# A change to a kernel

A Trainium2 kernel in raw Bass. Each change is traced through the code before it is run; then its result is given, and at the end why.

## The inputs

From the reference program:

~~~python
kernel_name = 'mk_xattn_seq_d2_seqx_r8_81db83'
~~~

The reference program's inputs, by name, type and shape:

~~~text
x: float32 [64, 64, 256]
ctx_2048: float32 [64, 64, 256]
mask_1x1xSxS2_fc1: float32 [1, 1, 64, 64]
mask_Bx1xSxS2_ff1: float32 [64, 1, 64, 64]
L0_xattn_ln1_s: float32 [256]
L0_xattn_ln1_b: float32 [256]
L0_xattn_w_qkv: float32 [256, 768]
L0_xattn_b_qkv: float32 [768]
L0_xattn_w_ao: float32 [256, 256]
L0_xattn_b_ao: float32 [256]
L0_xattn_ln2_s: float32 [256]
L0_xattn_ln2_b: float32 [256]
L0_xattn_w_q: float32 [256, 256]
L0_xattn_b_q: float32 [256]
L0_xattn_w_kv: float32 [256, 512]
L0_xattn_b_kv: float32 [512]
L0_xattn_w_co: float32 [256, 256]
L0_xattn_b_co: float32 [256]
L0_xattn_ln3_s: float32 [256]
L0_xattn_ln3_b: float32 [256]
L0_xattn_w1: float32 [256, 1024]
L0_xattn_b1: float32 [1024]
L0_xattn_w2: float32 [1024, 256]
L0_xattn_b2: float32 [256]
L1_xattn_ln1_w: float32 [256]
L1_xattn_ln1_b: float32 [256]
L1_xattn_ln2_w: float32 [256]
L1_xattn_ln2_b: float32 [256]
L1_xattn_maa_x: float32 [256]
L1_xattn_maa_w1: float32 [256, 160]
L1_xattn_maa_w2: float32 [5, 32, 256]
L1_xattn_maa_stack: float32 [1, 5, 256]
L1_xattn_time_decay: float32 [256]
L1_xattn_td_w1: float32 [256, 64]
L1_xattn_td_w2: float32 [64, 256]
L1_xattn_u: float32 [32, 8, 1]
L1_xattn_Wr: float32 [256, 256]
L1_xattn_Wk: float32 [256, 256]
L1_xattn_Wv: float32 [256, 256]
L1_xattn_Wg: float32 [256, 256]
L1_xattn_Wo: float32 [256, 256]
L1_xattn_gn_w: float32 [256]
L1_xattn_gn_b: float32 [256]
L1_xattn_ffn_maa_k: float32 [256]
L1_xattn_ffn_maa_r: float32 [256]
L1_xattn_Wfk: float32 [256, 256]
L1_xattn_Wfr: float32 [256, 256]
L1_xattn_Wfv: float32 [256, 256]
~~~

## The kernel

This version passes the check below. Parts that the changes do not touch are left out, as marked.

~~~python
import concourse.bass as bass
from concourse import mybir
from contextlib import ExitStack
import numpy as np
FP32 = mybir.dt.float32
ALU = mybir.AluOpType
ACT = mybir.ActivationFunctionType
AX = mybir.AxisListType
B, S, C = 64, 64, 256
P = 128
HALVES = C // P
TILES = B * S // P
BPT = P // S
NH, HD = 16, 16
PAIRS = NH // 2
F1 = 4 * C
EPS = 1e-5
MASKED = 10000.0
RH, RS = 32, 8
HPH = RH // HALVES
DM, DD, NMIX = 32, 64, 5
COLS = {}
for _name, _n in (("ln1_s", 2), ("ln1_b", 2), ("b_q_self", 2), ("b_k_self", 2), ("b_v_self", 2),
                  ("ln2_s", 2), ("ln2_b", 2), ("b_q_cross", 2), ("b_k_cross", 2), ("b_v_cross", 2),
                  ("ln3_s", 2), ("ln3_b", 2), ("b1", 8), ("r_ln1_w", 2), ("r_ln1_b", 2),
                  ("r_ln2_w", 2), ("r_ln2_b", 2), ("maa_x", 2), ("maa_stack", 2 * NMIX),
                  ("time_decay", 2), ("u", 2), ("gn_w", 2), ("gn_b", 2), ("ffn_maa_k", 2),
                  ("ffn_maa_r", 2)):
    COLS[_name] = (sum(n for _, n in COLS.values()), _n)
NCOLS = sum(n for _, n in COLS.values())
def ds(t, n):
    return bass.ds(t * n, n)
def later(n):
    return not isinstance(n, int) or n > 0
class Core:
    pass
def semaphores(nc, ctx, *names):
    return [ctx.enter_context(nc.semaphore(n)) for n in names]
def col(core, name, i):
    return core.cols[:, COLS[name][0] + i:COLS[name][0] + i + 1]
def norm_phase(core, name, *phases):
    nc = core.nc
    with ExitStack() as ctx:
        step, var_ready, std_ready = semaphores(nc, ctx, f"{name}_step", f"{name}_var_ready", f"{name}_std_ready")
        block = ctx.enter_context(nc.Block())
        st = core.stats[:, :].rearrange("p (t s) -> p t s", s=6)
        mean_even, m2_even, mean_odd, m2_odd = (st[:, :, i] for i in (1, 2, 4, 5))
        a, b, c = (core.norm_tmp[:, i, :] for i in range(3))
        if phases:
            @block.sync
            def _(sp):
                for phase in phases:
                    sp.wait_ge(core.loaded[phase], core.load_counts[phase])
        @block.vector
        def _(dve):
            nc.vector.tensor_tensor(a, m2_even, m2_odd, ALU.add)
            nc.vector.tensor_tensor(b, mean_even, mean_odd, ALU.subtract)
            nc.vector.tensor_tensor(core.neg_mean[:, :], mean_even, mean_odd, ALU.add).then_inc(step, 1)
            dve.wait_ge(step, 1)
            nc.vector.tensor_tensor(b, b, b, ALU.mult).then_inc(step, 1)
            dve.wait_ge(step, 2)
            nc.vector.tensor_scalar(b, b, 0.25, None, ALU.mult).then_inc(step, 1)
            dve.wait_ge(step, 3)
            nc.vector.scalar_tensor_tensor(out=c, in0=a, scalar=1.0 / C, in1=b, op0=ALU.mult,
                                           op1=ALU.add).then_inc(var_ready, 1)
            dve.wait_ge(std_ready, 1)
            nc.vector.reciprocal(core.rstd[:, :], a).then_inc(step, 1)
            dve.wait_ge(step, 4)
            nc.vector.scalar_tensor_tensor(out=core.neg_mean[:, :], in0=core.neg_mean[:, :], scalar=-0.5,
                                           in1=core.rstd[:, :], op0=ALU.mult, op1=ALU.mult)
        @block.scalar
# ... lines 72 to 78 stand in the diff
    bias_rows = [(core.rows[:, n, :], dram["rows"][n:n + 1, :].partition_broadcast(P)) for n in range(3)]
    core.loads = {
        "tables": [(core.cols[:, :], dram["cols"]), (core.ident[:, :], dram["ident"]),
                   (core.parity[:, :, :], dram["parity"]), (core.self_mask[:, :], dram["self_mask"])],
        "qkv": [whole["w_qkv"]],
        "self": [*bias_rows, whole["w_ao"]],
        "cross": [(core.cross_mask[:, :], dram["cross_mask"]), whole["w_q"], whole["w_kv"], whole["w_co"]],
        "gelu": [whole["w1"], whole["w2"]],
        "recurrent": [(core.head_sum[:, :, :], dram["head_sum"]),
                      (core.maa_w2a[:, :], dram["maa_w2"][0:P, :]), (core.state_rows[:, :, :, :], dram["state_rows"]),
                      (core.state0[:, :, :], dram["state0"]),
                      *[(core.maa_w2b[c * DD:c * DD + DM, c, :], dram["maa_w2"][P:P + DM, :]) for c in range(CH)],
                      *[(core.td_w2[c * DD:(c + 1) * DD, c, :], dram["td_w2"]) for c in range(CH)],
                      *[whole[name] for name in SECOND_WEIGHTS]],
    }
    core.load_counts = {phase: 16 * len(group) for phase, group in core.loads.items()}
def attention_phase(core):
    nc = core.nc
    LN_S, LN_B = ("ln1_s", "ln2_s"), ("ln1_b", "ln2_b")
    B_K, B_V = ("b_k_self", "b_k_cross"), ("b_v_self", "b_v_cross")
    WQ = ((core.w["w_qkv"], 0), (core.w["w_q"], 0))
    WK = ((core.w["w_qkv"], C), (core.w["w_kv"], 0))
    WV = ((core.w["w_qkv"], 2 * C), (core.w["w_kv"], C))
# ... lines 102 to 109 stand in the diff
            return ctx.enter_context(nc.sbuf_tensor(f"att_{name}", shape, FP32))
        xn = sb("xn", [P, 2, C])
        lnT = sb("lnT", [P, 2, HALVES, 2 * P])
        qT = sb("qT", [P, HALVES, P])
        k_heads = sb("k_heads", [P, HALVES, 2, P])
        values = core.values
        z = sb("z", [P, 2, HALVES, PAIRS * S])
        probs = sb("probs", [P, 2, PAIRS, P])
        zT = sb("zT", [P, PAIRS, P])
        row_max = sb("row_max", [P, 2, NH])
        recip = sb("recip", [P, NH])
        heads = sb("heads", [P, C])
        headsT = sb("headsT", [P, HALVES, P])
        encT = sb("encT", [P, 2, HALVES, 2 * P])
        KV = (lnT, encT)
        score_banks = core.banks[0:4]
        scores = core.psum[:, 0:4 * 512].rearrange("p (g n) -> p g n", n=512)
        proj, tr = core.banks[0], core.banks[1]
        qh = core.banks[4]
        out_banks = core.banks[5:7]
        outs = core.psum[:, 5 * 512:7 * 512].rearrange("p (e n) -> p e n", n=512)[:, :, 0:PAIRS * 32].rearrange(
            "p e (r d) -> p e r d", d=32)
        vv, kk = core.banks[7][:, 0:C], core.banks[7][:, C:2 * C]
        names = ("xn_ready xnT_ready ln_ready q_ready k_ready q_copied k_copied v_ready v_copied scores_ready masked biased "
                 "max_ready shifted probs_ready probsT_ready probsT_copied out_ready recip_ready heads_ready "
                 "headsT_ready headsT_copied proj_ready x_ready bias_added enc_loaded q_bias_set masks_set zeroed eps_set "
                 "stats_ready norm_step var_ready logged rstd_ready norm_ready").split()
        (xn_ready, xnT_ready, ln_ready, q_ready, k_ready, q_copied, k_copied, v_ready, v_copied, scores_ready, masked, biased,
         max_ready, shifted, probs_ready, probsT_ready, probsT_copied, out_ready, recip_ready, heads_ready,
         headsT_ready, headsT_copied, proj_ready, x_ready, bias_added, enc_loaded, q_bias_set, masks_set, zeroed, eps_set,
         stats_ready, norm_step, var_ready, logged, rstd_ready,
         norm_ready) = semaphores(nc, ctx, *(f"att_{s}" for s in names))
        x_loaded = semaphores(nc, ctx, *(f"x_part{i}_loaded" for i in range(len(X_PARTS))))
        block = ctx.enter_context(nc.Block())
        def there(k, t):
# ... lines 145 to 151 stand in the diff
            return not isinstance(t, int)
# ... lines 153 to 162 stand in the diff
                    body(1, 4 * i + (3 + j), (3 + j) % 4)
            for n in range(ALL - 5, ALL + 1):
                body(*divmod(n, TILES), n % 4)
        @block.sync
        def _(sp):
            def load(t, u):
                if later(t - 1):
                    sp.wait_ge(v_ready, TILES + t - 1)
                    sp.nop(nofuse=True)
                if later(t):
                    sp.wait_ge(enc_loaded, 32 * t)
                    sp.nop(nofuse=True)
# ... lines 175 to 187 stand in the diff
                load(2 * i, 0)
                load(2 * i + 1, 1)
        @block.gpsimd
        def _(pool):
            def add_bias(k, t):
                pool.wait_ge(xn_ready, k * TILES + t + 1)
                pool.nop(nofuse=True)
                xt = core.x[:, ds(t, C)]
                nc.gpsimd.tensor_tensor(xt, xt, core.rows[:, k, :], ALU.add).then_inc(bias_added, 1)
            def add_mask(k, t, u, half):
                bias = core.cross_bias[:, ds(t, S)] if k else core.self_bias[:, :]
                if k and not looped(t) and t == 0 and half == 0:
                    pool.wait_ge(masks_set, 2)
                pool.wait_ge(masked, HALVES * (k * TILES + t) + half + 1)
                if k:
                    pool.nop(nofuse=True)
                zs = z[:, u % 2, half, :].rearrange("p (h k) -> p h k", k=S)
                nc.gpsimd.tensor_tensor(zs, zs, bias.unsqueeze(1).to_broadcast([P, PAIRS, S]),
                                        ALU.add).then_inc(biased, 1)
            def subtract_max(k, t, u, half):
                pool.wait_ge(max_ready, HALVES * (k * TILES + t) + half + 1)
                zs = z[:, u % 2, half, :].rearrange("p (h k) -> p h k", k=S)
                peak = row_max[:, u % 2, half * PAIRS:(half + 1) * PAIRS]
                nc.gpsimd.tensor_tensor(zs, zs, peak.unsqueeze(2).to_broadcast([P, PAIRS, S]),
                                        ALU.subtract).then_inc(shifted, 1)
            def body(k, t, u):
                if there(*on(k, t, 4)):
                    add_bias(*on(k, t, 4))
                if there(*on(k, t, 2)):
                    for half in range(HALVES):
                        add_mask(*on(k, t, 2), u + 2, half)
                    for half in range(HALVES):
                        subtract_max(*on(k, t, 2), u + 2, half)
            nc.gpsimd.memset(core.eps[:, :], EPS).then_inc(eps_set, 1)
            nc.gpsimd.memset(core.values[:, :, :, :, :], 1.0).then_inc(core.ones_set, 1)
            nc.gpsimd.memset(core.maa_w2b[:, :, :], 0.0).then_inc(zeroed, 1)
            nc.gpsimd.memset(core.td_w2[:, :, :], 0.0).then_inc(zeroed, 1)
            pool.wait_ge(core.loaded["self"], core.load_counts["self"])
            pool.wait_ge(masks_set, 1)
            pool.nop(nofuse=True)
            periods(pool, body)
        @block.tensor
        def _(pe):
            def score(k, t):
                n = k * TILES + t
                pe.wait_ge(q_copied, n + 1)
                pe.wait_ge(k_copied, n + 1)
                if later(n):
                    pe.wait_ge(masked, HALVES * n)
                if later(n - 3):
                    pe.wait_ge(x_ready, n - 3)
                pe.wait_ge(ln_ready, n + 2 if there(*on(k, t, 1)) else ALL)
                for half in range(HALVES):
                    for g in range(4):
                        rows = slice(32 * g, 32 * (g + 1))
                        for b in range(BPT):
                            cols = slice(b * S, (b + 1) * S)
                            last = nc.tensor.matmul(
                                score_banks[g][cols, half * P:(half + 1) * P].rearrange("p (e k) -> p e k", e=2),
                                qT[rows, half, cols], k_heads[rows, half, :, cols], start=True, stop=True)
                last.then_inc(scores_ready, 1)
            def transpose_probs(k, t, u):
                n = k * TILES + t
                if later(n):
                    pe.wait_ge(heads_ready, n)
                for half in range(HALVES):
                    pe.wait_ge(probs_ready, HALVES * n + half + 1)
                    for j in range(4):
                        last = nc.tensor.transpose(out_banks[half][:, j * P:(j + 1) * P],
                                                   probs[:, u % 2, half * 4 + j, :], core.ident[:, :])
                    last.then_inc(probsT_ready, 1)
            def project_qk(k, t, u):
                n = k * TILES + t
                pe.wait_ge(ln_ready, n + 1)
                if n_is(n, 0):
                    pe.wait_ge(core.loaded["qkv"], core.load_counts["qkv"])
                if n_is(n, TILES):
                    pe.wait_ge(core.loaded["cross"], core.load_counts["cross"])
                if k:
                    pe.wait_ge(enc_loaded, 32 * t + 32)
# ... lines 268 to 271 left out
                for dst, (w, c0), src, done in ((kk, WK[k], KV[k], k_ready), (qh, WQ[k], lnT, q_ready)):
                    for half in range(HALVES):
                        for kb in range(HALVES):
                            last = nc.tensor.matmul(
                                dst[:, half * P:(half + 1) * P],
                                w[:, kb, c0 + half * P:c0 + (half + 1) * P], src[:, u % 2, kb, 0:P],
                                start=(kb == 0), stop=(kb == HALVES - 1))
                    last.then_inc(done, 1)
            def attend(k, t, u):
                n = k * TILES + t
                pe.wait_ge(v_copied, n + 1)
                pe.wait_ge(probsT_copied, HALVES * (n + 1))
                pe.nop(nofuse=True)
                for pair in range(PAIRS):
                    for e in range(2):
                        keys = slice(e * S, (e + 1) * S)
                        for b in range(BPT):
                            rows = slice(b * S, (b + 1) * S)
                            last = nc.tensor.matmul(out_banks[e ^ b][rows, pair * 32:pair * 32 + HD + 1], zT[keys, pair, rows],
                                                    values[keys, u, e ^ b, pair, :], start=True, stop=True)
                last.then_inc(out_ready, 1)
            def project_out(k, t):
                n = k * TILES + t
                pe.wait_ge(headsT_copied, n + 1)
                if n_is(n, 0):
                    pe.wait_ge(core.loaded["self"], core.load_counts["self"])
                pe.wait_ge(masked, HALVES * (n + 4) if there(*on(k, t, 3)) else HALVES * ALL)
                if not there(*on(k, t, 3)):
                    pe.wait_ge(x_ready, n)
                for kb in range(HALVES):
                    last = nc.tensor.matmul(proj[:, 0:C], headsT[:, kb, :], WO[k][:, kb, :],
                                            start=(kb == 0), stop=(kb == HALVES - 1))
                last.then_inc(proj_ready, 1)
            def transpose_in(k, t, u):
                n = k * TILES + t
                pe.wait_ge(xn_ready, n + 1)
                if later(n):
                    pe.wait_ge(ln_ready, n)
                if later(n - 1):
                    pe.wait_ge(masked, HALVES * (n - 1))
                for half in range(HALVES):
                    last = nc.tensor.transpose(tr[:, half * P:(half + 1) * P], xn[:, u % 2, half * P:(half + 1) * P],
                                               core.ident[:, :])
                last.then_inc(xnT_ready, 1)
            def transpose_heads(k, t):
                n = k * TILES + t
                pe.wait_ge(heads_ready, n + 1)
                pe.wait_ge(q_copied, n + 4 if there(*on(k, t, 3)) else ALL)
                for half in range(HALVES):
                    last = nc.tensor.transpose(qh[:, half * P:(half + 1) * P], heads[:, half * P:(half + 1) * P],
                                               core.ident[:, :])
                last.then_inc(headsT_ready, 1)
            def project_v(k, t, u):
                n = k * TILES + t
                wv, v0 = WV[k]
                pe.wait_ge(k_copied, n + 1)
                for e in range(2):
                    for kb in range(HALVES):
                        last = nc.tensor.matmul(
                            vv[:, e * P:(e + 1) * P].rearrange("p (r d) -> p r d", d=HD),
                            KV[k][:, u % 2, kb, e * S:e * S + P],
                            wv[:, kb, v0:v0 + C].rearrange("p (r e d) -> p r e d", e=2, d=HD)[:, :, e, :],
                            start=(kb == 0), stop=(kb == HALVES - 1))
                last.then_inc(v_ready, 1)
            def body(k, t, u):
                if there(*on(k, t, 2)):
                    score(*on(k, t, 2))
                if there(k, t):
                    transpose_probs(k, t, u)
                if there(*on(k, t, 3)):
                    project_qk(*on(k, t, 3), u + 3)
                if there(*on(k, t, 4)):
                    transpose_in(*on(k, t, 4), u + 4)
                if there(k, t):
                    attend(k, t, u)
                if there(*on(k, t, -1)):
                    project_out(*on(k, t, -1))
                if there(k, t):
                    transpose_heads(k, t)
                if there(*on(k, t, 3)):
                    project_v(*on(k, t, 3), u + 3)
            pe.wait_ge(core.loaded["tables"], core.load_counts["tables"])
            pe.wait_ge(core.ones_set, 1)
            periods(pe, body)
        @block.scalar
        def _(act):
# ... lines 358 to 365 stand in the diff
                nc.scalar.activation(core.rstd[:, part], core.norm_tmp[:, 0, part], ACT.Exp, scale=-0.5).then_inc(rstd_ready, 1)
            def normalise(k, t, u):
                n = k * TILES + t
                if later(n - 1):
                    act.wait_ge(xnT_ready, n - 1)
# ... lines 371 to 377 stand in the diff
                n = k * TILES + t
                act.wait_ge(xnT_ready, n + 1)
                if later(n - 1):
                    act.wait_ge(v_ready, n - 1)
                for half in range(HALVES):
                    last = nc.scalar.activation(lnT[:, u % 2, half, :].rearrange("p (n t) -> p n t", t=P),
                                                tr[:, half * P:(half + 1) * P].unsqueeze(1).to_broadcast([P, 2, P]),
                                                ACT.Identity, scale=col(core, LN_S[k], half), bias=col(core, LN_B[k], half))
                last.then_inc(ln_ready, 1)
            def copy_q(k, t):
                n = k * TILES + t
                act.wait_ge(q_ready, n + 1)
                if later(n):
                    act.wait_ge(scores_ready, n)
                for half in range(HALVES):
                    last = nc.scalar.activation(qT[:, half, :], qh[:, half * P:(half + 1) * P], ACT.Identity,
                                                scale=HD ** -0.5, bias=core.q_bias[:, k, half:half + 1])
                last.then_inc(q_copied, 1)
            def copy_values(k, t, u):
                n = k * TILES + t
                act.wait_ge(v_ready, n + 1)
                if later(n - 3):
                    act.wait_ge(out_ready, n - 3)
                nc.scalar.activation(values[:, u, :, :, 0:HD].rearrange("p b r d -> p (b r) d"),
                                     vv.rearrange("p (n d) -> p n d", d=HD), ACT.Copy).then_inc(v_copied, 1)
            def exps(k, t, u):
                n = k * TILES + t
                if later(n - 1):
                    act.wait_ge(probsT_ready, HALVES * (n - 1))
                for half in range(HALVES):
                    act.wait_ge(shifted, HALVES * n + half + 1)
                    nc.scalar.activation(probs[:, u % 2, half * 4:(half + 1) * 4, :].rearrange("p r k -> p (r k)"),
                                         z[:, u % 2, half, :], ACT.Exp).then_inc(probs_ready, 1)
            def copy_probs(k, t):
                n = k * TILES + t
                if later(n):
                    act.wait_ge(out_ready, n)
                for half in range(HALVES):
                    act.wait_ge(probsT_ready, HALVES * n + half + 1)
                    nc.scalar.activation(zT[:, half * 4:(half + 1) * 4, :].rearrange("p r q -> p (r q)"),
                                         out_banks[half], ACT.Copy).then_inc(probsT_copied, 1)
            def copy_heads(k, t):
                n = k * TILES + t
                act.wait_ge(headsT_ready, n + 1)
                if later(n):
                    act.wait_ge(proj_ready, n)
                for half in range(HALVES):
                    last = nc.scalar.activation(headsT[:, half, :], qh[:, half * P:(half + 1) * P], ACT.Identity,
                                                bias=col(core, B_V[k], half))
                last.then_inc(headsT_copied, 1)
            def body(k, t, u):
                if there(k, t):
                    copy_probs(k, t)
                if there(*on(k, t, 1)):
                    exps(*on(k, t, 1), u + 1)
                if there(*on(k, t, 3)):
                    copy_q(*on(k, t, 3))
                if there(*on(k, t, 4)):
                    copy_ln(*on(k, t, 4), u + 4)
                for i in range(2, len(LN_PARTS)):
                    if n_is(k * TILES + t, NORM_AT[i]):
                        invert_deviations(i)
                if there(*on(k, t, 5)):
                    normalise(*on(k, t, 5), u + 5)
                if there(k, t):
# ... lines 443 to 451 stand in the diff
            act.wait_ge(eps_set, 1)
            invert_deviations(0)
            invert_deviations(1)
            periods(act, body)
        @block.vector
        def _(dve):
            mean_even, m2_even, mean_odd, m2_odd = (
                core.stats[:, :].rearrange("p (t s) -> p t s", s=6)[:, :, i] for i in (1, 2, 4, 5))
            def load_stats(i):
                dve.wait_ge(x_loaded[i], 16)
                for t in range(starts[i], starts[i + 1]):
                    nc.vector.bn_stats(core.stats[:, t * 6:(t + 1) * 6],
                                       core.x[:, t * C:(t + 1) * C]).then_inc(stats_ready, 1)
            def variances(i):
                part = slice(*LN_PARTS[i])
                a, b, c = (core.norm_tmp[:, j, part] for j in range(3))
                dve.wait_ge(stats_ready, LN_PARTS[i][1] if i < SELF_NORMS else TILES + LN_PARTS[i][1])
                if i >= SELF_NORMS:
                    dve.wait_ge(xn_ready, LN_PARTS[i][1])
                    dve.wait_ge(norm_ready, i)
                nc.vector.tensor_tensor(a, m2_even[:, part], m2_odd[:, part], ALU.add)
                nc.vector.tensor_tensor(b, mean_even[:, part], mean_odd[:, part], ALU.subtract)
                nc.vector.tensor_tensor(core.neg_mean[:, part], mean_even[:, part], mean_odd[:, part],
                                        ALU.add).then_inc(norm_step, 1)
                dve.wait_ge(norm_step, 3 * i + 1)
                nc.vector.tensor_tensor(b, b, b, ALU.mult).then_inc(norm_step, 1)
                dve.wait_ge(norm_step, 3 * i + 2)
                nc.vector.tensor_scalar(b, b, 0.25, None, ALU.mult).then_inc(norm_step, 1)
                dve.wait_ge(norm_step, 3 * i + 3)
                nc.vector.scalar_tensor_tensor(out=c, in0=a, scalar=1.0 / C, in1=b, op0=ALU.mult,
                                               op1=ALU.add).then_inc(var_ready, 1)
            def shifts(i):
                part = slice(*LN_PARTS[i])
                dve.wait_ge(rstd_ready, i + 1)
                nc.vector.scalar_tensor_tensor(out=core.neg_mean[:, part], in0=core.neg_mean[:, part], scalar=-0.5,
                                               in1=core.rstd[:, part], op0=ALU.mult, op1=ALU.mult).then_inc(norm_ready, 1)
            def apply_mask(k, t, u):
                n = k * TILES + t
                mask = core.cross_mask[:, ds(t, S)] if k else core.self_mask[:, :]
                dve.wait_ge(scores_ready, n + 1)
                if later(n - 1):
                    dve.wait_ge(probs_ready, HALVES * (n - 1))
                for half in range(HALVES):
                    nc.vector.tensor_tensor(
                        z[:, u % 2, half, :].rearrange("p (g e k) -> p g e k", g=4, e=2),
                        scores[:, :, half * P:(half + 1) * P].rearrange("p g (e k) -> p g e k", e=2),
                        mask.unsqueeze(1).unsqueeze(1).to_broadcast([P, 4, 2, S]), ALU.mult).then_inc(masked, 1)
            def find_max(k, t, u, half):
                dve.wait_ge(biased, HALVES * (k * TILES + t) + half + 1)
                nc.vector.tensor_reduce(out=row_max[:, u % 2, half * PAIRS:(half + 1) * PAIRS],
                                        in_=z[:, u % 2, half, :].rearrange("p (h k) -> p h k", k=S),
                                        op=ALU.max, axis=AX.X).then_inc(max_ready, 1)
            def pad_keys(k, t):
                n = k * TILES + t
                dve.wait_ge(k_ready, n + 1)
                if later(n):
                    dve.wait_ge(scores_ready, n)
                for half in range(HALVES):
                    last = nc.vector.scalar_tensor_tensor(
                        out=k_heads[:, half, :, :].rearrange("p e (b t) -> p e b t", t=S),
                        in0=kk[:, half * P:(half + 1) * P].unsqueeze(1).to_broadcast([P, 2, P]).rearrange(
                            "p e (b t) -> p e b t", t=S),
                        scalar=col(core, B_K[k], half),
                        in1=core.parity[:, :, :].unsqueeze(3).to_broadcast([P, 2, BPT, S]), op0=ALU.add, op1=ALU.mult)
                last.then_inc(k_copied, 1)
            def divide(k, t):
                n = k * TILES + t
                dve.wait_ge(out_ready, n + 1)
                nc.vector.reciprocal(recip[:, :].rearrange("p (e r) -> p e r", e=2),
                                     outs[:, :, :, HD]).then_inc(recip_ready, 1)
                dve.wait_ge(recip_ready, n + 1)
                if later(n):
                    dve.wait_ge(headsT_ready, n)
                nc.vector.tensor_tensor(
                    heads[:, :].rearrange("p (r e d) -> p e r d", e=2, d=HD), outs[:, :, :, 0:HD],
                    recip[:, :].rearrange("p (e r) -> p e r", e=2).unsqueeze(3).to_broadcast([P, 2, PAIRS, HD]),
                    ALU.mult).then_inc(heads_ready, 1)
            def add_residual(k, t):
                n = k * TILES + t
                xt = core.x[:, ds(t, C)]
                dve.wait_ge(proj_ready, n + 1)
                dve.wait_ge(bias_added, n + 1)
                nc.vector.tensor_tensor(xt, proj[:, 0:C], xt, ALU.add).then_inc(x_ready, 1)
                dve.wait_ge(x_ready, n + 1)
                nc.vector.bn_stats(core.stats[:, ds(t, 6)], xt).then_inc(stats_ready, 1)
            def cross_masks():
                dve.wait_ge(core.loaded["cross"], core.load_counts["cross"])
                nc.vector.tensor_scalar(core.cross_bias[:, :], core.cross_mask[:, :], -1.0, MASKED, ALU.add,
# ... lines 540 to 557 stand in the diff
                if there(k, t):
# ... lines 559 to 568 stand in the diff
            for k, kind in enumerate(("self", "cross")):
                b_q = COLS[f"b_q_{kind}"][0]
                last = nc.vector.tensor_scalar_mul(core.q_bias[:, k, :], core.cols[:, b_q:b_q + 2], HD ** -0.5)
            last.then_inc(q_bias_set, 1)
            nc.vector.tensor_scalar(core.self_bias[:, :], core.self_mask[:, :], -1.0, MASKED, ALU.add,
                                    ALU.mult).then_inc(masks_set, 1)
            shifts(0)
            load_stats(1)
            variances(1)
            shifts(1)
            periods(dve, body)
MIX = (1, 2, 0, 3, 4)
NW, NV, NK, NR, NG = range(NMIX)
CH = 2
RT = CH * P
RB = RT // S
RUNS = B * S // RT
JG = 2
GROUPS_R = HALVES * RS // JG
JQ = P // RH
PER_SUM = JQ // JG
PAIRS_J = RS // JG
LAST_USE = [max(n for n in range(GROUPS_R) if n // PER_SUM // HALVES * JQ + n % PER_SUM * JG == JG * pair)
            for pair in range(PAIRS_J)]
POOL_SUM = 1
SUMS = GROUPS_R * JG // JQ
HIDDEN = F1 // P
UPS = HIDDEN // 2
def group(n):
    q, part = divmod(n, PER_SUM)
    return q % HALVES, q // HALVES * JQ + part * JG
def late_phase(core):
    nc = core.nc
    w = core.w
    with ExitStack() as ctx:
        def sb(name, shape):
            return ctx.enter_context(nc.sbuf_tensor(f"late_{name}", shape, FP32))
        gxn = sb("gxn", [P, CH, C])
        glnT = sb("glnT", [P, HALVES, RT])
        hT = sb("hT", [P, HIDDEN, RT])
        run_stats = sb("run_stats", [P, CH, 6])
        moments = sb("moments", [P, 2 * CH + CH * RH])
        log_var = sb("log_var", [P, CH + CH * RH])
        rstd = sb("rstd", [P, CH + CH * RH])
        neg_mean = sb("neg_mean", [P, CH])
        shift = sb("shift", [P, CH])
        xn = sb("xn", [P, CH, C])
        xa = sb("xa", [P, HALVES, RB, S + 1])
        sx = sb("sx", [P, HALVES, RB, S])
        xin = sb("xin", [P, HALVES, RT])
        mixer_a = sb("mixer_a", [P, RT])
        mixer_b = sb("mixer_b", [P, P])
        mixed = sb("mixed", [P, 2, HALVES, RT])
        xm = sb("xm", [P, 2, HALVES, RT])
        decay_in = sb("decay_in", [P, P])
        decay_exp = sb("decay_exp", [P, HALVES * RB, S])
        gate_tanh = sb("gate_tanh", [P, HALVES * RT])
        gates = sb("gates", [P, 2, HALVES * RT])
        kT = sb("kT", [P, 2, HALVES, RB, S])
        rT = sb("rT", [P, 2, HALVES, RT])
        v = sb("v", [P, 2, CH, C])
        v_rep = sb("v_rep", [P, CH, RS, C])
        wT = sb("wT", [P, 2, HALVES, JG, RB, S])
        bonus = sb("bonus", [P, HALVES, RT])
        u_sum = sb("u_sum", [P, HALVES, RH])
        bonus_v = sb("bonus_v", [P, 2, CH * C])
        st = sb("st", [P, GROUPS_R, JG, RB, S])
        o = sb("o", [P, HALVES * RT])
        centred = sb("centred", [P, CH * C])
        squares = sb("squares", [P, CH * C])
        mean = sb("mean", [P, CH * RH])
        on = sb("on", [P, CH * C])
        onT = sb("onT", [P, HALVES * RT])
        yT = sb("yT", [P, HALVES * RT])
        small, even, odd, proj, o_bank, mlp = core.banks[0:6]
        v_banks = core.banks[6:8]
        names = ("gxn_ready gxnT_ready gln_ready up_ready gelu_ready down_ready mlp_bias mlp_x run_stats_ready moments_ready "
                 "logged rstd_ready shift_ready "
                 "xn_ready xnT_ready xa_ready u_ready sx_ready xin_ready mixer_ready mixer_tanh mix_ready mixed_ready "
                 "xm_ready decay_ready decay_tanh proj_ready copied gate_ready gate_done decay_expd w_ready "
# ... lines 649 to 651 left out
        sem = dict(zip(names, semaphores(nc, ctx, *(f"late_{n}" for n in names))))
        (gxn_ready, gxnT_ready, gln_ready, up_ready, gelu_ready, down_ready, mlp_bias, mlp_x, run_stats_ready, moments_ready,
         logged, rstd_ready, shift_ready,
         xn_ready, xnT_ready, xa_ready, u_ready, sx_ready, xin_ready, mixer_ready, mixer_tanh, mix_ready, mixed_ready,
# ... lines 656 to 664 left out
        def bodies(eng, body):
            for s in range(-3, 4):
                body(s, s % 2)
            with eng.Fori(2, (RUNS - 4) // 2) as i:
# ... lines 669 to 673 left out
        def _(pool):
# ... lines 675 to 702 left out
            def read(r, u, n):
                pool.wait_ge(scanned, r * GROUPS_R + n + 1)
                half, _ = group(n)
# ... lines 706 to 732 left out
        def _(pe):
# ... lines 734 to 765 left out
            def transpose(r):
                pe.wait_ge(xn_ready, r + 1)
# ... lines 768 to 966 left out
        def _(act):
# ... lines 968 to 991 left out
            def normalise(r):
# ... lines 993 to 1003 left out
                last.then_inc(xn_ready, 1)
# ... lines 1005 to 1152 left out
        def _(dve):
# ... lines 1154 to 1317 left out
def run_pairs(eng, body):
    body(0, 0)
    body(1, 1)
    with eng.Fori(1, RUNS // 2 - 2) as i:
# ... lines 1322 to 1327 left out
def channel_phase(core, out):
    nc = core.nc
    w = core.w
    with ExitStack() as ctx:
        def sb(name, shape):
            return ctx.enter_context(nc.sbuf_tensor(f"ch_{name}", shape, FP32))
# ... lines 1334 to 1341 left out
        names = ("xn_ready xnT_ready xc_ready first_slot sx_ready mixed_ready key_ready relu_ready kk_ready recept_ready "
                 "rr_ready value_ready rv_ready out_ready stored").split()
        (xn_ready, xnT_ready, xc_ready, first_slot, sx_ready, mixed_ready, key_ready, relu_ready, kk_ready, recept_ready,
# ... lines 1345 to 1347 left out
        def _(sp):
            with sp.Fori(0, RUNS) as s:
                sp.wait_ge(out_ready, s + 1)
                sp.dma_start(out[:, ds(s, CH * C)], core.x[:, ds(s, CH * C)]).then_inc(stored, 16)
            sp.wait_ge(stored, 16 * RUNS)
        @block.gpsimd
        def _(pool):
# ... lines 1355 to 1363 left out
        def _(pe):
            def transpose(s, u):
                pe.wait_ge(xn_ready, s + 1)
# ... lines 1367 to 1416 left out
        def _(act):
# ... lines 1418 to 1446 left out
        def _(dve):
            def normalise(s, u):
# ... lines 1449 to 1454 left out
                last.then_inc(xn_ready, 1)
            def shift(s, u):
# ... lines 1457 to 1467 left out
                for half in range(HALVES):
                    for dst, name in ((xk, "ffn_maa_k"), (xr, "ffn_maa_r")):
                        last = nc.vector.scalar_tensor_tensor(
                            out=dst[:, u, half, :].rearrange("p (b t) -> p b t", t=S), in0=sx[:, half, :, :],
# ... lines 1472 to 1498 left out
def build(nc, dram, out):
    core = Core()
    core.nc, core.dram = nc, dram
    with ExitStack() as ctx:
# ... lines 1503 to 1508 left out
        core.weights, core.w = {}, {}
        core.x = sb("x", [P, TILES * C])
        core.cols = sb("cols", [P, NCOLS])
        core.ident = sb("ident", [P, P])
        core.stats = sb("stats", [P, TILES * 6])
        core.norm_tmp = sb("norm_tmp", [P, 3, TILES])
        core.neg_mean = sb("neg_mean", [P, TILES])
        core.rstd = sb("rstd", [P, TILES])
        core.eps = sb("eps", [P, 1])
        core.psum = ctx.enter_context(nc.psum_tensor("psum", [P, 8 * 512], FP32))
        core.banks = [core.psum[:, i * 512:(i + 1) * 512] for i in range(8)]
        core.head_sum = sb("head_sum", [P, HALVES, P])
        core.maa_w2a, core.maa_w2b = sb("maa_w2a", [P, C]), sb("maa_w2b", [P, CH, C])
        core.td_w2 = sb("td_w2", [P, CH, C])
        core.state_rows = sb("state_rows", [P, 2, HALVES, B])
        core.state0 = sb("state0", [P, HALVES * RS, B])
        core.rows = sb("rows", [P, 3, C])
# ... lines 1526 to 1528 left out
        phases = ("tables", "qkv", "self", "cross", "gelu", "recurrent")
        core.loaded = dict(zip(phases, semaphores(nc, ctx, *(f"{phase}_weights_loaded" for phase in phases))))
# ... lines 1531 to 1544 left out
def lay_out(inputs):
# ... lines 1546 to 1565 left out
    out = {
        "x": rows(a["x"].reshape(B * S, C)),
        "cols": np.ascontiguousarray(np.concatenate([per_channel(vectors[k]) for k in COLS], axis=1)),
# ... lines 1569 to 1591 left out
def kernel(**inputs):
# ... lines 1593 to 1596 left out
    dram = {k: nc.dram_tensor(f"in_{k}", v.shape, mybir.dt.from_np(v.dtype), kind="ExternalInput").ap()
            for k, v in arrays.items()}
    out = nc.dram_tensor("out", [P, TILES * C], FP32, kind="ExternalOutput").ap()
    build(nc, dram, out)
    result = run_bass_kernel_spmd(nc, [{f"in_{k}": v for k, v in arrays.items()}], core_ids=[0]).results[0]["out"]
    return np.ascontiguousarray(result.reshape(P, TILES, C).transpose(1, 0, 2).reshape(B, S, C))
~~~

## The check

Each version is built for the chip and then run in the instruction-level simulator with its race detector on. The run must end, and the outputs must be finite and agree with the reference within bounds. A version can fail by a data race, a semaphore race, a deadlock, NaN or inf, wrong values, a read of memory that it has not written, or a refusal by the build. The simulator fills memory that was never written with NaN and refuses most reads of bytes that still belong to an earlier tile.

## Change 1, to the kernel above

~~~diff
--- before.py
+++ after.py
@@ -72,7 +72,7 @@
         def _(act):
             act.wait_ge(var_ready, 1)
             nc.scalar.activation(a, c, ACT.Sqrt, bias=core.eps[:, :]).then_inc(std_ready, 1)
-X_PARTS = (2, 6, 8, 16)
+X_PARTS = (2, 6, 4, 4, 4, 4, 4, 4)
 def begin_loads(core):
     dram = core.dram
     whole = {name: (core.weights[name][:, :], dram[name]) for name in (*FIRST_WEIGHTS, *SECOND_WEIGHTS)}
@@ -102,8 +102,8 @@
     WO = (core.w["w_ao"], core.w["w_co"])
     ALL = 2 * TILES
     starts = [sum(X_PARTS[:i]) for i in range(len(X_PARTS) + 1)]
-    LN_PARTS = [*zip(starts, starts[1:]), (0, 24), (24, TILES)]
-    SELF_NORMS, FIRST_CROSS, ALL_NORMS = len(X_PARTS), len(X_PARTS) + 1, len(X_PARTS) + 2
+    LN_PARTS = [(0, 2), (2, 8), (8, TILES), (0, 24), (24, TILES)]
+    SELF_NORMS, FIRST_CROSS, ALL_NORMS = 3, 4, 5
     begin_loads(core)
     with ExitStack() as ctx:
         def sb(name, shape):
@@ -145,7 +145,7 @@
             return not isinstance(t, int) or 0 <= k * TILES + t < ALL
         def on(k, t, d):
             return divmod(k * TILES + t + d, TILES) if isinstance(t, int) else (k, t + d)
-        NORM_AT = {2: -1, 3: 1, SELF_NORMS: TILES - 5, SELF_NORMS + 1: TILES + 1}
+        NORM_AT, STATS_AT = {2: 1, SELF_NORMS: TILES - 6, SELF_NORMS + 1: TILES + 2}, -7
         def n_is(n, value):
             return isinstance(n, int) and n == value
         def looped(t):
@@ -153,10 +153,10 @@
         def periods(eng, body):
             for n in range(-5, 3):
                 body(*divmod(n, TILES), n % 4)
-            with eng.Fori(0, (TILES - 8) // 4) as i:
+            with eng.Fori(0, (TILES - 12) // 4) as i:
                 for j in range(4):
                     body(0, 4 * i + (3 + j), (3 + j) % 4)
-            for n in range(TILES - 5, TILES + 3):
+            for n in range(TILES - 9, TILES + 3):
                 body(*divmod(n, TILES), n % 4)
             with eng.Fori(0, (TILES - 8) // 4) as i:
                 for j in range(4):
@@ -175,13 +175,22 @@
                 for copy in range(2):
                     sp.dma_start(encT[:, u % 2, :, copy * P:(copy + 1) * P],
                                  core.dram["enc"][:, :, ds(t, P)]).then_inc(enc_loaded, 16)
-            for i, loaded in enumerate(x_loaded):
+            def load_x(i):
                 cols = slice(starts[i] * C, starts[i + 1] * C)
-                sp.dma_start(core.x[:, cols], core.dram["x"][:, cols]).then_inc(loaded, 16)
+                sp.dma_start(core.x[:, cols], core.dram["x"][:, cols]).then_inc(x_loaded[i], 16)
+            def load_weights(phase):
+                for dst, src in core.loads[phase]:
+                    sp.dma_start(dst, src).then_inc(core.loaded[phase], 16)
+            load_x(0)
+            load_weights("tables")
+            load_weights("qkv")
+            load_x(1)
+            load_weights("self")
+            for i in range(2, len(X_PARTS)):
+                load_x(i)
             sp.wait_ge(zeroed, 2)
             for phase in ("cross", "gelu", "recurrent"):
-                for dst, src in core.loads[phase]:
-                    sp.dma_start(dst, src).then_inc(core.loaded[phase], 16)
+                load_weights(phase)
             load(0, 0)
             load(1, 1)
             with sp.Fori(1, TILES // 2) as i:
@@ -358,8 +367,8 @@
             def invert_deviations(i):
                 part = slice(*LN_PARTS[i])
                 act.wait_ge(var_ready, i + 1)
-                if i == SELF_NORMS:
-                    act.wait_ge(xn_ready, TILES)
+                if i >= SELF_NORMS:
+                    act.wait_ge(xn_ready, LN_PARTS[i][1])
                 nc.scalar.activation(core.norm_tmp[:, 0, part], core.norm_tmp[:, 2, part], ACT.Ln,
                                      bias=core.eps[:, :]).then_inc(logged, 1)
                 act.wait_ge(logged, i + 1)
@@ -371,7 +380,7 @@
                 if k:
                     act.wait_ge(norm_ready, FIRST_CROSS if not looped(t) and t < LN_PARTS[SELF_NORMS][1] else ALL_NORMS)
                 else:
-                    act.wait_ge(norm_ready, SELF_NORMS if looped(t) else [t < stop for stop in starts[1:]].index(True) + 1)
+                    act.wait_ge(norm_ready, SELF_NORMS if looped(t) else [t < stop for _, stop in LN_PARTS].index(True) + 1)
                 nc.scalar.activation(xn[:, u % 2, :], core.x[:, ds(t, C)], ACT.Identity, scale=core.rstd[:, ds(t, 1)],
                                      bias=core.neg_mean[:, ds(t, 1)]).then_inc(xn_ready, 1)
             def copy_ln(k, t, u):
@@ -443,9 +452,6 @@
                     copy_heads(k, t)
                 if there(*on(k, t, 3)):
                     copy_values(*on(k, t, 3), (u + 3) % 4)
-            for phase in ("tables", "qkv", "self"):
-                for dst, src in core.loads[phase]:
-                    act.dma_start(dst, src).then_inc(core.loaded[phase], 16)
             nc.scalar.preload_act_table_set("natural_log_exp_and_others")
             act.wait_ge(core.loaded["tables"], core.load_counts["tables"])
             act.wait_ge(q_bias_set, 1)
@@ -540,18 +546,12 @@
                                         ALU.mult).then_inc(masks_set, 1)
             def body(k, t, u):
                 n = k * TILES + t
-                for i in range(SELF_NORMS, len(LN_PARTS)):
-                    if n_is(n, NORM_AT[i]):
-                        variances(i)
                 if n_is(n, TILES - 4):
                     cross_masks()
                 if there(*on(k, t, 2)):
                     apply_mask(*on(k, t, 2), u + 2)
                 if there(*on(k, t, 3)):
                     pad_keys(*on(k, t, 3))
-                for i in range(2, len(LN_PARTS)):
-                    if n_is(n, NORM_AT[i]):
-                        shifts(i)
                 if there(*on(k, t, 2)):
                     find_max(*on(k, t, 2), u + 2, 0)
                     find_max(*on(k, t, 2), u + 2, 1)
@@ -559,10 +559,14 @@
                     divide(k, t)
                 if there(*on(k, t, -1)):
                     add_residual(*on(k, t, -1))
-                for i in range(2, SELF_NORMS):
+                for i in range(2, len(X_PARTS)):
+                    if n_is(n, STATS_AT + i):
+                        load_stats(i)
+                for i in range(2, len(LN_PARTS)):
                     if n_is(n, NORM_AT[i] - 1):
-                        load_stats(i)
                         variances(i)
+                    if n_is(n, NORM_AT[i]):
+                        shifts(i)
             load_stats(0)
             variances(0)
             dve.wait_ge(core.loaded["tables"], core.load_counts["tables"])
~~~

### Trace

1. The diff, in order.
- `X_PARTS` goes from 4 parts to 8, so there are 8 `x_loaded` semaphores.
- `LN_PARTS` becomes fixed ranges; `SELF_NORMS, FIRST_CROSS, ALL_NORMS = 3, 4, 5`.
- `NORM_AT` becomes {2: 1, 3: 26, 4: 34}, and `STATS_AT` is -7.
- `periods`: the first loop is shortened and the unrolled middle starts at TILES-9.
- SP: `load_x` and `load_weights`; the "tables", "qkv" and "self" loads move here from ACT.
- ACT `invert_deviations`: the `xn_ready` wait covers every i >= 3.
- ACT `normalise`: the index is taken over `LN_PARTS`.
- ACT prologue: its DMA loop goes.
- DVE body: the cross-norm variances and the shifts move to the end of the body, and `load_stats` gets a loop of its own there.

2. Constants. TILES = 32 and ALL = 64. `X_PARTS` sums to 2+6+24 = 32, so `starts` = 0, 2, 8, 12, 16, 20, 24, 28, 32. `LN_PARTS` = (0,2), (2,8), (8,32), (0,24), (24,32), indices 0 to 4. The keys of `NORM_AT` are 2, 3, 4, which `range(2, len(LN_PARTS))` visits exactly.

3. Does `periods` still cover each n once? Prologue: -5..2. Loop: (32-12)//4 = 5 trips of 4, n = 3..22. Middle: 23..34. The second loop has 6 trips, 35..58, and the tail is 59..64. In the loop u is (3+j)%4, matching n%4, and n = 23 gives 3. No gap or repeat. The `n_is` events at 25, 26, 28, 33 and 34 are all unrolled integers, as are 0 and 1.

4. SP loads. Each phase semaphore receives 16 per DMA from one place, and consumers wait for the full `load_counts`. Does a removed ACT DMA leave a consumer uncovered? PE waits "tables", "qkv" and "self"; ACT and DVE wait "tables"; Pool waits "self". None depended on the issuing queue. Nor do these loads overlap the Pool memsets: `maa_w2b` and `td_w2` are in "recurrent", still behind `sp.wait_ge(zeroed, 2)`, which only needs Pool's opening memsets. Each x part has its own semaphore, so no two in-flight DMAs share one count that is waited on partially, the hazard the Trainium skill's DMA page warns of.

5. Statistics of the raw x. The prologue does `load_stats(0)` and `(1)`: `stats_ready` 8, meeting `variances(0)` at 2 and `variances(1)` at 8. In the body, `n_is(n, STATS_AT + i)` for i = 2..7 gives n = -5..0, each 4 tiles: 32 after n = 0. At n = 0 `variances(2)` follows `load_stats(7)` and waits for `LN_PARTS[2][1]` = 32, since 2 < `SELF_NORMS`. Could a residual's increment stand in for a raw one? The first `add_residual` is at n = 1, so the 32 are exactly the raw ones. `norm_step` is 6 by then and the waits are 7, 8, 9: right.

6. Could x or the stats be altered before they are read? `add_bias` waits for `xn_ready` of its tile, hence for normalise, hence `norm_ready`. Tiles 8 and up need `norm_ready` 3, after `variances(2)`. Residual `bn_stats` at n = 1 writes stats columns of tile 0, while `variances(2)` read 8..31. Disjoint.

7. First self norms on ACT. `normalise(n+5)`: at n = 2 it is tile 7, index 1, wait 2. At n = 3 (looped) it is tile 8, wait 3. `invert_deviations(2)` is at ACT n = 1, needing `var_ready` 3 from DVE n = 0; `shifts(2)` ends DVE n = 1. Is there a cycle? DVE n = 1 needs `proj_ready` 1 from PE body 1, which needs `headsT_copied` 1 (ACT n = 0), xn up to tile 5 (ACT n = 0) and probsT copies of tile 1 at the start of ACT n = 1, ahead of the invert. Nothing there needs tile 8. For unrolled n = 23..26, tiles 28..31 test the stops [2, 8, 32, 24, 32]: the first True is index 2, wait 3. Correct.

8. First cross norm. `variances(3)` at DVE n = 25, after `add_residual(24)`: `stats_ready` is 32+25 = 57, the wait is 56, and tiles 0..23 lie inside it. The `xn_ready` 24 wait protects `neg_mean[0:24]`, whose readers are normalise 0..23. `norm_ready` 3 protects `norm_tmp`, whose last reader was invert 2. On ACT, invert 3 at n = 26 waits for `xn_ready` 24 and overwrites `rstd[0:24]`, while normalise 24..31 reads other columns. So the weaker wait (24, formerly 32) suffices.

9. Does ACT n = 26 block what DVE n = 25 needs? DVE 25 needs `proj_ready` 25: PE body 25 runs `transpose_in(29)` (xn from ACT n = 24), `attend(25)` (`copy_probs(25)` at ACT n = 25) and `project_out(24)` (`headsT_copied` 25, ACT n = 24; `masked` 56 from `apply_mask(27)` earlier in DVE 25). All come from ACT at or before 25. `shifts(3)` ends DVE 26; its `add_residual(25)` needs ACT 25's `copy_heads`. `normalise(32)` at ACT 27 waits for `norm_ready` 4 = `FIRST_CROSS`. No cycle.

10. Second cross norm. `variances(4)` at n = 33 waits for `stats_ready` 64; after `add_residual(32)` it is 65, and that extra bn_stats touches tile 0, outside 24..31. Its `xn_ready` 32 is met at ACT n = 26, and `norm_ready` 4 at DVE 26. Invert 4 is at ACT 34 and `shifts(4)` at DVE 34. Unrolled cross tiles 0..7 wait for 4; looped tiles from 40 (n = 35) wait for 5. PE body 34's needs come from ACT 33 and 34's early copies, as in step 9.

11. The changed DVE order (variances after `add_residual`) leaves `find_max` and `apply_mask` untouched; `norm_tmp` and `neg_mean` belong to the norm chain only. The seed waits on `norm_step` for i = 3, 4 are 10..15, matching counts 9 and 12 beforehand. Four more semaphores are few; an exact total cannot be formed from the printed lines, but the attention scope lists 36 plus 8, and the Trainium skill's overview gives 256 per core.

12. Weighing. The riskiest new access is the early overwrite of `rstd[0:24]` by invert 3 while tiles up to 31 are still to be normalised; it is closed by `act.wait_ge(xn_ready, LN_PARTS[i][1])` and disjoint columns. No fault was found, so the forecast is that this version passes.

Verdict before the run: it passes the check (chance of passing: 91 in 100).

### Result

The version passed the check. It also gave the right result on a Trainium2 chip.

## Why change 1 passed

A near version deadlocked:

~~~text
DeadlockException: Deadlock detected!
simulate(): machine quiescent with 8 timeline(s) still parked — deadlock:
  Core 0: ACT waits for an instruction of its own.
  The program has branches, so an instruction said to be still to come may never run.
  Core 0: ACT is stuck at I-3964 (Activation, kernel.py:372): att_xn_ready (Sem107) is 31 and must be >= 32. ACT I-3969 (Activation, kernel.py:384) would add 1, but comes 3 instructions after this wait, on the same engine; 12 more instructions would add to it.
[cut]
~~~

From that version to this one:

~~~diff
--- before.py
+++ after.py
@@ -368,6 +368,6 @@
                 part = slice(*LN_PARTS[i])
                 act.wait_ge(var_ready, i + 1)
-                if i == SELF_NORMS:
-                    act.wait_ge(xn_ready, TILES)
+                if i >= SELF_NORMS:
+                    act.wait_ge(xn_ready, LN_PARTS[i][1])
                 nc.scalar.activation(core.norm_tmp[:, 0, part], core.norm_tmp[:, 2, part], ACT.Ln,
                                      bias=core.eps[:, :]).then_inc(logged, 1)
~~~

The riskiest place is ACT body n = 26. `NORM_AT` sets `SELF_NORMS: TILES - 6`, so `invert_deviations(3)` runs there, and the body runs it before `normalise(*on(k, t, 5), u + 5)`, which is tile 31. At that point ACT has normalised tiles 0 to 30, so `xn_ready` stands at 31 at most.

The near version kept `if i == SELF_NORMS: act.wait_ge(xn_ready, TILES)`. That asks for 32, and the 32nd increment is tile 31's, later on the same engine. The message says this: `att_xn_ready` "is 31 and must be >= 32", and the instruction that "would add 1" comes "3 instructions after this wait, on the same engine". That instruction is likely the `normalise` of tile 31.

The rule, from the code and the message, is that an engine cannot wait for an increment it issues only later in its own stream.

The passing line is `act.wait_ge(xn_ready, LN_PARTS[i][1])`. For i = 3 it asks for 24, whose last increment comes from `normalise` of tile 23 in body 18. It still protects what it must: the norm overwrites `rstd` for tiles 0 to 23, while tiles 24 to 31 read other columns. For i = 4 it asks for 32, which is reached in body 26, before `invert_deviations(4)` in body 34.

The trace in hindsight. Step 8 decided it: it placed invert 3 at n = 26, named the wait of 24 and showed that tiles 24 to 31 read other `rstd` columns. The trace took the lower count as sufficient against an early overwrite; it did not say that 32 cannot be met there, because `xn_ready` is 31 before tile 31's `normalise`. Step 9 tested ACT n = 26 only against what DVE n = 25 needs, not against ACT's own order. The result settles the cycle doubts of steps 7, 9 and 10.

To carry over. When a norm step is moved to an earlier body, recount each wait on a semaphore that its own engine increments: the target must be reached by instructions issued before the wait, and the waits or drains ahead of the step must together still cover every reader of the columns overwritten.
